# A change to a kernel

A Trainium2 kernel in raw Bass. Each change is traced through the code before it is run; then its result is given, and at the end why.

## The inputs

From the reference program:

~~~python
kernel_name = 'mk_decoder_postln_d2_seqx_r8_7eb2ee'
~~~

The reference program's inputs, by name, type and shape:

~~~text
x: float32 [8, 128, 256]
ctx_2048: float32 [8, 128, 256]
mask_Bx1xSxS_fk0: float32 [8, 1, 128, 128]
L0_attn_w_qkv: float32 [3072, 256]
L0_attn_w_out: float32 [256, 2048]
L0_attn_q_norm_w: float32 [64]
L0_attn_k_norm_w: float32 [64]
L0_xattn_Wq: float32 [256, 256]
L0_xattn_Wk: float32 [256, 256]
L0_xattn_Wv: float32 [256, 256]
L0_xattn_Wo: float32 [256, 256]
L0_xattn_gate: float32 [1, 32, 1, 1]
L0_ffn_gate_w: float32 [16, 256]
L0_ffn_w_gate: float32 [16, 176, 256]
L0_ffn_w_up: float32 [16, 176, 256]
L0_ffn_w_down: float32 [16, 256, 176]
L1_attn_W_qkv: float32 [768, 256]
L1_attn_b_qkv: float32 [768]
L1_attn_W_out: float32 [256, 256]
L1_attn_b_out: float32 [256]
L1_xattn_Wq: float32 [256, 256]
L1_xattn_bq: float32 [256]
L1_xattn_Wkv: float32 [256, 512]
L1_xattn_bkv: float32 [512]
L1_xattn_Wp: float32 [256, 256]
L1_xattn_bp: float32 [256]
L1_ffn_gate_w: float32 [256, 768]
L1_ffn_up_w: float32 [256, 768]
L1_ffn_down_w: float32 [768, 256]
L1_ffn_gate_scale: float32 [768]
L1_ffn_up_scale: float32 [768]
L1_ffn_down_scale: float32 [256]
~~~

## The kernel

This version passes the check below. Parts that the changes do not touch are left out, as marked.

~~~python
from contextlib import ExitStack
import numpy as np
import concourse.bass as bass
from concourse import mybir
F32 = mybir.dt.float32
BF16 = mybir.dt.bfloat16
FP8 = mybir.dt.float8e4
U32 = mybir.dt.uint32
I16 = mybir.dt.int16
FP16 = mybir.dt.float16
ALU = mybir.AluOpType
ACT = mybir.ActivationFunctionType
X = mybir.AxisListType.X
REDUCE_ABSMAX = bass.bass_isa.ReduceOp.absmax
P = 128
TILES = 8
D = 256
KD = D // P
H0, KV0, HD0 = 32, 8, 64
HX, HDX = 32, 8
H1, HD1 = 16, 16
E, F, TOPK = 16, 176, 6
EF = E * F
FB = EF // P
I1 = 768
IB = I1 // P
PAD = 32
STK = 64
GH = 4
# ... lines 30 to 33 left out
HB = [3] * 6 + [4]
HB0 = [sum(HB[:j]) for j in range(len(HB))]
# ... lines 36 to 39 left out
WIDE = 128
GX = HX // GH
G1 = H1 // GH
class Order:
    def __init__(self, keys):
        self.at = {key: n for n, key in enumerate(keys)}
        self.count = len(keys)
# ... lines 47 to 53 stand in the diff
    return [(kind, b if kind == "x" else b + 1, 2 * i + j) for kind, i in MIXED
            if (b >= 0 if kind == "x" else b < LAST) for j in range(2)]
# ... lines 56 to 72 stand in the diff
def transposes0():
    keys = [("k0", 0, 0), ("k0", 0, 1)] + [("q0", 0, j) for j in range(4)]
# ... lines 75 to 91 stand in the diff
                    keys.append(("qk", n, *j))
                elif what == "kT":
                    keys += [("k0", m, 0), ("k0", m, 1)]
                elif what == "qT":
                    keys.append(("q0", m, *j))
    return keys
def projections0():
# ... lines 99 to 113 stand in the diff
def norms0():
    keys = []
    for b in range(-1, TILES):
        keys += [("x2", b)] if b >= 0 else []
        keys += [("x1", b + 1)] if b < LAST else []
        keys += [("x3", b)] if b >= 0 else []
    return keys
T0, P0, NORMS0 = Order(transposes0()), Order(projections0()), Order(norms0())
GROUPS0 = [group for b in range(-1, TILES) for group in phase(b)]
G0 = Order(GROUPS0)
LANES, XINS = 2, 3
# ... lines 125 to 130 left out
HT = TILES // 2
# ... lines 132 to 136 left out
    keys = []
# ... lines 138 to 148 left out
    keys = []
# ... lines 150 to 156 left out
PIECE = 512
# ... lines 158 to 169 left out
    at, end = e * F, (e + 1) * F
# ... lines 171 to 175 left out
        self.proj = sem(f"proj{name}")
        self.proj_taken = sem(f"proj_taken{name}")
        self.trans = sem(f"trans{name}")
        self.trans_taken = sem(f"trans_taken{name}")
        self.scores = sem(f"scores{name}")
# ... lines 181 to 188 left out
        self.res, self.stats, self.mean_var, self.rstd = res, stats, mean_var, rstd
# ... lines 190 to 197 left out
        self.att, self.attT, self.x4T, self.q2, self.stack, self.max2 = att, attT, x4T, q2, stack, max2
        self.x6 = x6
        self.stored = sem(f"stored_lane{i}")
def decoder(nc, a, mid, keys_dram, values_dram, out, debug=6):
    ctx = ExitStack()
    with ctx:
# ... lines 204 to 207 left out
        def sem(name):
            return ctx.enter_context(nc.semaphore(name))
        w_qkv0 = sb("w_qkv0", [P, KD, (H0 + 2 * KV0) * HD0])
        w_out0 = sb("w_out0", [P, H0 * HD0 // P, D])
# ... lines 212 to 216 left out
        w_down = w_moe[:, 2 * KD * EF:3 * KD * EF].rearrange("p (k n) -> p k n", k=FB)
# ... lines 218 to 271 left out
        w_kv2 = over.take(KD, 2 * D)
# ... lines 273 to 276 left out
        kf, kq, r1, r2 = (over.take(D) for _ in range(4))
# ... lines 278 to 280 left out
        xin = sb("xin", [P, D])
        xinT = sb("xinT", [P, KD, P])
        ctxT = sb("ctxT", [P, KD, P])
        mask_in = sb("mask_in", [P, P])
        xa, xb, xc = (sb(n, [P, D]) for n in ("xa", "xb", "xc"))
        xaT, xbT = (sb(n, [P, KD, P]) for n in ("xaT", "xbT"))
        xT = {0: xinT, 1: xaT, 2: xbT}
        res = sb("res", [P, D])
        stats = sb("stats", [P, 6])
        mean_var = sb("mean_var", [P, 2])
        rstd = sb("rstd", [P, 1])
        carrier = sb("carrier", [P, 1])
        big = sb("big", [P, 2 * HX * PAD])
        bigT = sb("bigT", [P, FB, P])
# ... lines 295 to 299 left out
        akT = sb("akT", [P, KV0, P])
# ... lines 301 to 309 left out
        heads_words = w_out0[:].rearrange("p a b -> p (a b)")
        q0T = heads_words[:, 0:16 * P].rearrange("p (a b) -> p a b", a=16)
        k0T = heads_words[:, 16 * P:24 * P].rearrange("p (a b) -> p a b", a=8)
        qk_pad = big[:, 0:2 * HX * PAD].rearrange("p (h d) -> p h d", d=PAD)
# ... lines 314 to 319 stand in the diff
        oT = squares
        o_back = ropes[:, 0:2, :]
# ... lines 322 to 328 left out
        ps_o = ps("ps_o", [P, 2, 512])
# ... lines 330 to 334 left out
        ps_d = ps_o[:, 0, :]
# ... lines 336 to 339 left out
        def hT_block(k):
            return hT[:, k % 6, :] if k < HB0[6] else probsT[:, 0, (k - HB0[6]) * P:(k - HB0[6] + 1) * P]
# ... lines 342 to 345 left out
        ld_kv2 = sem("ld_kv2")
# ... lines 347 to 352 left out
        ld_out0 = sem("ld_out0")
# ... lines 354 to 365 left out
        squared = sem("squared")
        msq = sem("msq")
# ... lines 368 to 373 stand in the diff
        o_read = sem("o_read")
        logit_max = sem("logit_max")
# ... lines 376 to 379 left out
        downed = sem("downed")
        mid_stored = sem("mid_stored")
        L0, L1 = Layer(sem, "0", T0, P0), Layer(sem, "1", T1, P1)
        N0 = Norms(sem, "0", res, stats, mean_var, rstd)
# ... lines 384 to 410 left out
        def flat(ap):
            return ap.rearrange("p a b -> p (a b)")
        def region(t):
            return Region(t[:].rearrange("p a b -> p (a b)"))
        freed, outs, keys, dups = region(w_out0), region(w_outx), region(akT), Region(kdup[:].rearrange(
            "p a b c -> p (a b c)"))
# ... lines 417 to 458 left out
        def _(sp):
# ... lines 460 to 471 left out
            sp.dma_start(xin[:], a["x"][0]).then_inc(ld_xin, 16)
            sp.dma_start(ctxT[:], a["ctxT"][0]).then_inc(ld_ctx, 16)
            sp.dma_start(mask_in[:], a["mask"][0]).then_inc(ld_mask, 16)
            for t, src in ((w_router[:], two("wT_router")), (w_gu, two("wT_gu")),
                           (w_down, a["wT_down"].rearrange("(k p) n -> p k n", p=P))):
                sp.dma_start(t, src).then_inc(ld_w["moe"], 16)
            sp.sem_inc(mid_stored, 16)
            sp.sem_inc(keys_stored, 16)
            sp.sem_inc(values_stored, 16)
            for b in range(-1, TILES):
                n, m = b + 1, b + 2
                if n < TILES:
                    if b >= 0:
                        sp.wait_ge(L0.masked, n * GX)
                        sp.dma_start(mask_in[:], a["mask"][n]).then_inc(ld_mask, 16)
                    sp.wait_ge(L0.scores, G0.done(0, ("a", n, KV0 - 1)))
                    sp.dma_start(w_out0[:], a["wT_out0"].rearrange("(k p) n -> p k n", p=P)).then_inc(ld_out0, 16)
                if m < TILES:
                    if b < 0:
                        sp.wait_ge(L0.proj, P0.done(0, ("v", 0)))
                        sp.dma_start(xinT[:], a["xT"][1]).then_inc(ld_xT, 16)
# ... lines 493 to 499 stand in the diff
                                   (w_out1, two("wT_out1")), (w_q2, two("L1_xattn_Wq")), (w_p2, two("L1_xattn_Wp")),
                                   (b_out1, row("L1_attn_b_out", D)), (b_q2, row("L1_xattn_bq", D)),
                                   (b_p2, row("L1_xattn_bp", D)), (s_down1, row("L1_ffn_down_scale", D))):
                        sp.dma_start(t, src).then_inc(ld_w["l1"], 16)
                if n < TILES:
                    sp.wait_ge(L0.proj_taken, P0.done(0, ("v2", n)))
                    sp.dma_start(values_dram[n], value_tile).then_inc(values_stored, 16)
                if m < TILES:
                    sp.dma_start(ctxT[:], a["ctxT"][m]).then_inc(ld_ctx, 16)
                if m + 1 < TILES:
                    sp.wait_ge(L0.proj, P0.done(0, ("v", m)))
                    sp.dma_start(xinT[:], a["xT"][m + 1]).then_inc(ld_xT, 16)
                if n < TILES:
                    sp.wait_ge(L0.trans_taken, T0.done(0, ("c", n, 1)))
                    sp.dma_start(keys_dram[n], key_stackT).then_inc(keys_stored, 16)
                if 0 <= b < LAST:
                    sp.wait_ge(N0.x_ready, NORMS0.done(0, ("x3", b)))
                    sp.dma_start(mid[b], xc[:]).then_inc(mid_stored, 16)
# ... lines 518 to 593 left out
        def _(act):
# ... lines 595 to 604 left out
            def evac(L, key, dst, n=512):
                act.wait_ge(L.trans, L.t.done(0, key))
                src = ps_t[:, L.t.at[key] % 2, 0:n]
                nc.scalar.activation(dst, src.bitcast(BF16) if dst.dtype == BF16 else src, ACT.Copy)\
                    .then_inc(L.trans_taken, 1)
            def sums_evac(b, n):
                act.wait_ge(L0.summed, G0.done(0, ("x", b, 4 * n + 3)))
                if n >= 2:
                    act.wait_ge(L0.trans, T0.done(0, ("b", b, n - 2)))
                nc.scalar.activation(oT[:, n % 2, :], ps_o[:, 0, :], ACT.Copy).then_inc(oT_ready, 1)
            def back_evac(b, n):
# ... lines 616 to 621 stand in the diff
                    for n, at in sets.items():
                        if s == at + 1:
# ... lines 624 to 629 stand in the diff
                            act.wait_ge(L0.summed, at - 1)
                        evac(L0, ("p", *groups[s - 2]), probsT[:, at % 2, :])
                    if s < len(groups):
                        at = G0.at[groups[s]]
# ... lines 634 to 638 left out
            def square(t, c):
                key = (PROJ[c], t)
                act.wait_ge(L0.proj, P0.done(0, key))
                if c >= 2:
                    act.wait_ge(msq, t * 5 + c - 1)
                nc.scalar.activation(squares[:, c % 2, :], ps_p[:, P0.at[key] % 2, :], ACT.Square)\
# ... lines 645 to 651 stand in the diff
                evac(L0, ("q0", t, j), flat(q0T[:, 4 * j:4 * j + 4, :]))
# ... lines 653 to 672 stand in the diff
                                         bias=router[:, 0, 0:1], accum_out=router[:, 0, 1:2]).then_inc(logit_exp, 1)
                for e in range(E):
                    if own:
# ... lines 676 to 680 left out
                    for what, *j in beside_expert(b, e, AFTER):
                        if what in PROJ[:5]:
                            square(m, PROJ.index(what))
                        elif what == "kT":
# ... lines 685 to 693 stand in the diff
                            evac(L0, ("qk", n, j[0]), flat(qkT[:, 4 * j[0]:4 * j[0] + 4, :]))
                        elif what == "h":
                            if 2 <= j[0] < 6:
                                act.wait_ge(downed, b * (len(HB) - 1) + j[0] - 1)
                            evac(L0, ("h", b, j[0]), hT_batch(j[0]), HB[j[0]] * P)
# ... lines 699 to 787 left out
        def _(dve):
# ... lines 789 to 809 left out
            def link(ins):
                links[0] += 1
                ins.then_inc(L0.chain, 1)
                dve.wait_ge(L0.chain, links[0])
            def carry_wait():
# ... lines 815 to 834 stand in the diff
                now, ahead = groups[s] if s < len(groups) else None, groups[s - 1] if s else None
                def scores_of(at):
                    return heads(score_bank(at), GH)
                if now:
                    at = G0.at[now]
                    p = heads(probs[:, at % 4, :], GH)
                    dve.wait_ge(L0.scores, at + 1)
                    if is_masked(now):
                        if at >= 4:
                            dve.wait_ge(L0.trans, T0.done(0, ("p", *GROUPS0[at - 4])))
                        nc.vector.tensor_tensor(p, scores_of(at), mask_in[:].unsqueeze(1).broadcast_to([P, GH, P]),
                                                ALU.add).then_inc(L0.masked, 1)
                if ahead:
                    last = G0.at[ahead]
                    q = heads(probs[:, last % 4, :], GH)
                    if not is_masked(ahead) and last >= 4:
                        dve.wait_ge(L0.trans, T0.done(0, ("p", *GROUPS0[last - 4])))
                    dve.wait_ge(L0.maxed, last + 1)
                    nc.vector.tensor_tensor(q, q if is_masked(ahead) else scores_of(last),
                                            row_max[:, last % 4, :].unsqueeze(2).broadcast_to([P, GH, P]),
                                            ALU.subtract).then_inc(L0.shifted, 1)
                if now:
                    if is_masked(now):
                        dve.wait_ge(L0.masked, now[1] * GX + now[2] + 1)
# ... lines 859 to 861 left out
            def rotate(t, c):
                table, key = rope_k if c == 0 else rope_q, (PROJ[c], t)
# ... lines 864 to 869 stand in the diff
                    dve.wait_ge(L0.proj_taken, P0.done(0, (PROJ[c - 1], t)))
                nc.vector.tensor_tensor(t1, src, table[:, 0, :].unsqueeze(1).broadcast_to([P, 8, HD0]), ALU.mult)
                nc.vector.tensor_tensor(t2[:, :, 0:half], src[:, :, half:HD0],
                                        table[:, 1, 0:half].unsqueeze(1).broadcast_to([P, 8, half]), ALU.mult)
                link(nc.vector.tensor_tensor(t2[:, :, half:HD0], src[:, :, 0:half],
                                             table[:, 1, half:HD0].unsqueeze(1).broadcast_to([P, 8, half]),
                                             ALU.mult))
                nc.vector.tensor_tensor(t1, t1, t2, ALU.add).then_inc(L0.proj_taken, 1)
# ... lines 878 to 882 left out
            def scale_heads(t, c):
# ... lines 884 to 890 stand in the diff
                    nc.vector.tensor_tensor(kdup[:, :, 0, :], t1, r, ALU.mult)
                    nc.vector.tensor_tensor(kdup[:, :, 1, :], t1, r, ALU.mult).then_inc(normed, 1)
                else:
                    nc.vector.tensor_tensor(heads(big[:, 512 * (c - 1):512 * c], 8), t1, r, ALU.mult)\
                        .then_inc(normed, 1)
            def take(key, dst, n):
                dve.wait_ge(L0.proj, P0.done(0, key))
                nc.vector.tensor_copy(dst, heads(bank(L0, key, n * dst.shape[-1]), n)).then_inc(L0.proj_taken, 1)
            def out0_norm(t, g):
                dve.wait_ge(L0.summed, G0.done(0, ("a", t, g)))
                o = heads(ps_o[:, 1, :], GH)
                if g >= 2:
                    dve.wait_ge(out0_ready, t * KV0 + g - 1)
                r = recips0[:, g % 2, :]
                link(nc.vector.reciprocal(r, o[:, :, HD0]))
                nc.vector.tensor_tensor(heads(big[:, 512 * (g // 2):512 * (g // 2 + 1)], 8)[:, g % 2::2, :],
                                        o[:, :, 0:HD0], r.unsqueeze(2).broadcast_to([P, GH, HD0]), ALU.mult)\
                    .then_inc(out0_ready, 1)
            def sums_taken(b, n):
                h0, dst = 16 * (n % 2), (att if n < 2 else res)[:]
                dve.wait_ge(L0.trans_taken, T0.done(0, ("b", b, n)))
# ... lines 912 to 914 left out
                dst = dst[:, HDX * h0:HDX * (h0 + 16)].rearrange("p (i j d) -> p j i d", i=4, j=4)
# ... lines 916 to 920 left out
            def heads_phase(b):
                groups, sets = phase(b), set_steps(b)
                for s in range(len(groups) + 4):
                    if s >= 4 and groups[s - 4][0] == "a":
# ... lines 925 to 930 stand in the diff
            def rotate_x(n):
                hh = HDX // 2
                dve.wait_ge(L0.proj, P0.done(0, ("qkx", n)))
                src = bank(L0, ("qkx", n)).rearrange("p (s h d) -> p s h d", s=2, h=HX)
                t1 = ropes[:, 0, :].rearrange("p (s h d) -> p s h d", s=2, h=HX)
                t2 = ropes[:, 1, :].rearrange("p (s h d) -> p s h d", s=2, h=HX)
                for s in range(2):
# ... lines 938 to 941 left out
                    ins = nc.vector.tensor_tensor(t2[:, s, :, hh:HDX], src[:, s, :, 0:hh], rope_x[:, 1, s, hh:HDX]
                                                  .unsqueeze(1).broadcast_to([P, HX, hh]), ALU.mult)
                ins.then_inc(L0.proj_taken, 1)
                dve.wait_ge(L0.proj_taken, P0.done(0, ("qkx", n)))
                nc.vector.tensor_tensor(qk_pad[:, :, 0:HDX], heads(ropes[:, 0, :], 2 * HX),
                                        heads(ropes[:, 1, :], 2 * HX), ALU.add).then_inc(qkx_ready, 1)
            def context_bias(n, what):
                dve.wait_ge(ld_kv2, 16 * 2)
                if what == "kf":
                    dve.wait_ge(L0.proj, P0.done(0, ("k2", n)))
                    nc.vector.tensor_tensor(kf, bank(L0, ("k2", n), D), b_kv2[:, 0:D], ALU.add)\
                        .then_inc(L0.proj_taken, 1)
                else:
                    dve.wait_ge(L0.proj, P0.done(0, ("v2", n)))
                    dve.wait_ge(values_stored, n * 16 + 16)
                    nc.vector.tensor_tensor(value_tile, bank(L0, ("v2", n), D), b_kv2[:, D:2 * D], ALU.add)\
                        .then_inc(L0.proj_taken, 1)
# ... lines 959 to 1006 left out
            def round_fp8(name, j):
                src, dst = {"gate": (ffn_gate, w_gate1), "up": (ffn_up, w_up1), "down": (ffn_down, w_down1)}[name]
                src = src[:, j * PIECE:(j + 1) * PIECE]
                dst = flat(dst)[:, j * PIECE:(j + 1) * PIECE]
                f8a, f8b = round_low.bitcast(FP8)[:, 0:PIECE], round_high.bitcast(FP8)[:, 0:PIECE]
                if j == 0:
                    dve.wait_ge(ld_w["down1" if name == "down" else "ffn"], 16 if name == "down" else 16 * 2)
# ... lines 1014 to 1020 left out
            def beside_experts(b):
                n, m = b + 1, b + 2
                own, following = b >= 0, n < TILES
                if own:
                    sums_taken(b, 2)
                if following:
                    take(("ck", n), ak_pad[:, :, 0:HDX], HX)
                    take(("cv", n), avx[:, :, 0:HDX], HX)
                if own:
# ... lines 1030 to 1042 stand in the diff
                    if own:
                        g, u = ps_e[e % XB][:, 0:F], ps_e[e % XB][:, F:2 * F]
# ... lines 1045 to 1047 left out
                        for at, end in segments(e):
                            if at >= RING:
                                dve.wait_ge(L0.trans, T0.done(0, ("h", b, ((end - 1) % RING) // (3 * P))))
                            ins = nc.vector.scalar_tensor_tensor(
                                hid[:, at % RING:(end - 1) % RING + 1], t[:, at - e * F:end - e * F],
                                router[:, 6, e:e + 1], u[:, at - e * F:end - e * F], ALU.mult, ALU.mult)
                        ins.then_inc(hidden, 1)
# ... lines 1055 to 1062 stand in the diff
                            take(("vx", n), vx[:, :, 0:HDX], HX)
                        elif what == "r":
                            rotate(m, j[0])
                        elif what == "s":
                            scale_heads(m, j[0])
                        elif what == "v":
                            take(("v", m), v0[:, :, 0:HD0], KV0)
                    if b == LAST and e == E - 4:
                        for lane in lanes:
                            step(nc.vector.memset(lane.stack, 0.0))
                    if b == LAST and e == E - 2:
# ... lines 1074 to 1082 stand in the diff
                if c >= 1:
                    scale_heads(0, c - 1)
            take(("v", 0), v0[:, :, 0:HD0], KV0)
# ... lines 1086 to 1091 stand in the diff
                ins.then_inc(L1.chain, 1)
                return marks[0]
            def until(m):
                dve.wait_ge(L1.chain, m)
            def link1(ins):
                until(mark(ins))
            dve.wait_ge(ld_w["l1"], 16 * 9)
            def norm_in(N, t, key, add, scale=None, more=None):
                res, stats, mean_var = (x[t % LANES] for x in (N.res, N.stats, N.mean_var))
# ... lines 1101 to 1106 left out
                else:
                    dve.wait_ge(L1.proj, L1.p.done(0, (key, t)))
                    nc.vector.tensor_tensor(res, bank(L1, (key, t), D), add if scale is None else scale, op)\
                        .then_inc(L1.proj_taken, 1)
                    dve.wait_ge(L1.proj_taken, L1.p.done(0, (key, t)))
# ... lines 1112 to 1121 left out
            def shift_pair(s, pair):
                for G in (G1 * s + 2 * pair, G1 * s + 2 * pair + 1):
                    psum, m = heads(ps_s[:, G % 2, :], GH), row_max[:, G % 4, :]
# ... lines 1125 to 1141 left out
            def add_bias(p, i):
                lane, name = lane_of(p), ("q1", "k1", "v1")[i]
                dst = lane.v[:, :, 0:HD1] if i == 2 else lane.qk_pad[:, H1 * i:H1 * (i + 1), 0:HD1]
# ... lines 1145 to 1147 left out
            def queries(q):
                lane, q2s = lane_of(q), q2ss[:, q]
                q2 = lane.q2
                dve.wait_ge(L1.proj, L1.p.done(0, ("q2", q)))
                nc.vector.tensor_tensor(q2, bank(L1, ("q2", q), D), b_q2, ALU.add).then_inc(L1.proj_taken, 1)
# ... lines 1153 to 1162 left out
                for part in range(3):
                    ins = nc.vector.tensor_copy(lane.stack[:, :, 16 * part:16 * part + 16], heads(q2, H1))
# ... lines 1165 to 1296 left out
        def _(pe):
# ... lines 1298 to 1300 left out
            def project(L, key, xTi, w, col, width, kk=None):
                n, last = L.p.at[key], w.shape[1]
                kk = range(last) if kk is None else kk
                if n >= 2 and kk[0] == 0:
                    pe.wait_ge(L.proj_taken, L.p.done(0, key) - 2)
                for k in kk:
                    ins = nc.tensor.matmul(ps_p[:, n % 2, 0:width], xTi[:, k, :], w[:, k, col:col + width],
                                           start=(k == 0), stop=(k == last - 1))
                if kk[-1] == last - 1:
                    ins.then_inc(L.proj, 1)
            def transpose(L, key, src, nblocks, bf=False, fill=0, ready=None):
                t = L.t.at[key]
                if t >= 2:
                    pe.wait_ge(L.trans_taken, L.t.done(0, key) - 2)
                dense(ps_t[:, t % 2, :], fill)
                if ready:
                    pe.wait_ge(*ready)
                dst = ps_t[:, t % 2, :].bitcast(BF16) if bf else ps_t[:, t % 2, :]
                for i in range(nblocks):
                    ins = nc.tensor.transpose(dst[:, i * P:(i + 1) * P], src(i), ident_b[:] if bf else ident[:])
                ins.then_inc(L.trans, 1)
            def taken(L, key):
                pe.wait_ge(L.trans_taken, L.t.done(0, key))
# ... lines 1324 to 1327 left out
            def pair_scores(first):
# ... lines 1329 to 1340 left out
                for i in range(GH):
                    for j in range(2):
# ... lines 1343 to 1350 left out
                        ins = nc.tensor.matmul(score_bank(at + j)[:, i * P:(i + 1) * P], q, k, start=kind == "x",
# ... lines 1352 to 1354 left out
            def group_sum(L, b, g, dst, v):
                pe.wait_ge(L.trans_taken, L.t.done(0, ("p", g)))
                for i in range(GH):
                    ins = nc.tensor.matmul(dst(i), probsT[:, g % 2, i * P:(i + 1) * P], v(i), start=True, stop=True)
                ins.then_inc(L.summed, 1)
            def head_sums(group):
# ... lines 1361 to 1368 left out
                for i in range(GH):
                    turned_probs = probsT[:, at % 2, i * P:(i + 1) * P]
                    if kind == "a":
                        ins = nc.tensor.matmul(ps_o[:, 1, i * WIDE:(i + 1) * WIDE], turned_probs,
                                               wide(v0_wide, head0(g, i) // 4, HD0 + 1), start=True, stop=True)
                    else:
                        ins = nc.tensor.matmul(ps_o[PAD * i:PAD * i + HDX + 1, 0, g % 4 * P:(g % 4 + 1) * P],
                                               (vx if g < GX else avx)[:, headx(g % GX, i), :], turned_probs,
                                               start=True, stop=True)
                ins.then_inc(L0.summed, 1)
            def wide(ap, n, w):
                return ap[:, n * w:n * w + WIDE]
            def x_transpose(key, x):
                transpose(L0, key, lambda k: x[:, k * P:(k + 1) * P], KD,
                          ready=(N0.x_ready, NORMS0.done(0, key)))
            def padded(ap, first):
                return ap[:, first:first + 4, :].rearrange("p a b -> p (a b)")
# ... lines 1386 to 1394 left out
            def q0_transposes(t, j):
                pe.wait_ge(normed, t * 5 + j + 2)
                transpose(L0, ("q0", t, j), lambda i: big[:, (4 * j + i) * P:(4 * j + i + 1) * P], 4)
# ... lines 1398 to 1420 stand in the diff
                    for n, last in sets.items():
                        if s == last + 3:
                            sums_back(b, n)
# ... lines 1424 to 1438 stand in the diff
                if own:
# ... lines 1440 to 1462 stand in the diff
                    x_transpose(("x2", b), xb)
                    taken(L0, ("x2", b))
                    pe.wait_ge(ld_w["moe"], 16 * 3)
                    project(L0, ("logits", b), xT[2], w_router, 0, E)
                for e in range(E):
# ... lines 1468 to 1473 stand in the diff
                                                   stop=(k == KD - 1))
                        ins.then_inc(gate_up, 1)
                    for what, *j in beside_expert(b, e, AFTER):
                        if what in PROJ:
                            project_in(m, what)
                        elif what == "kT":
# ... lines 1480 to 1489 stand in the diff
                            taken(L0, ("x1", n))
# ... lines 1491 to 1501 stand in the diff
                        elif what == "h":
                            pe.wait_ge(hidden, b * E + h_ready(j[0]) + 1)
# ... lines 1504 to 1514 stand in the diff
                                transpose(L0, ("c", n, half), lambda i: key_stack[:, 8 * half + 2 * i:8 * half + 2 * i + 2]
                                          .rearrange("p a b -> p (a b)"), 4, bf=True)
            dense(ps_o[:, 0, :], 1)
# ... lines 1518 to 1524 left out
            project_in(0, "q3")
# ... lines 1526 to 1528 left out
            q0_transposes(0, 3)
# ... lines 1530 to 1535 stand in the diff
            def turn(key, n, src, nblocks, bf=False):
                transpose(L1, (key, n), src, nblocks, bf=bf)
            def turned(key, n):
                pe.wait_ge(L1.trans_taken, L1.t.done(0, (key, n)))
            def causal_scores(s, pair):
# ... lines 1541 to 1546 left out
                for n in range(GH):
                    for j in range(2):
                        g = 2 * pair + j
                        rows, at = slice(PAD * g, PAD * g + HD1), head1(g, n) // 4
                        ins = nc.tensor.matmul(ps_s[:, j, n * P:(n + 1) * P], lane.qkT[rows, at, :],
                                               lane.qkT[rows, 4 + at, :], start=False, stop=n == GH - 1)
                        if n == GH - 1:
                            ins.then_inc(L1.scores, 1)
# ... lines 1555 to 1741 left out
    arrays["ctxT"] = tiles_T(g["ctx_2048"])
# ... lines 1743 to 1761 left out
    keys = nc.dram_tensor("keys", (TILES, P, H1 // 2, P), BF16, kind="Internal").ap()
# ... lines 1763 to 1772 left out
~~~

## The check

Each version is built for the chip and then run in the instruction-level simulator with its race detector on. The run must end, and the outputs must be finite and agree with the reference within bounds. A version can fail by a data race, a semaphore race, a deadlock, NaN or inf, wrong values, a read of memory that it has not written, or a refusal by the build. The simulator fills memory that was never written with NaN and refuses most reads of bytes that still belong to an earlier tile. The race detector takes semaphore waits and drains, with what follows from them, as order. Queue order serves between TensorE's matmuls and transposes, except in the row-tile case below; on another engine it does not order a compute instruction's write after an earlier compute instruction's read, whatever the distance. It also counts as data races, when nothing orders them, two engines on one PSUM bank and 32-partition quadrant, reads included; two matmuls from different row tiles of one tiling mode into one bank and quadrant; and two Pool instructions in which different Q7 cores both read or both write the same 16 partitions, the cores being counted from each operand's start partition. A wait on an engine's compute instruction covers its earlier compute instructions. Most reads of SBUF or PSUM bytes last written under another tensor's name are refused, padding included.

## Change 1, to the kernel above

~~~diff
--- before.py
+++ after.py
@@ -47,7 +47,7 @@
         assert len(self.at) == self.count
     def done(self, tile, key):
         return self.at[key] + 1
-MIXED = [("x", 0), ("a", 0), ("x", 1), ("x", 2), ("a", 1), ("x", 3), ("x", 4), ("a", 2), ("x", 5), ("a", 3), ("x", 6),
+MIXED = [("x", 0), ("a", 0), ("x", 1), ("a", 1), ("x", 2), ("a", 2), ("x", 3), ("a", 3), ("x", 4), ("x", 5), ("x", 6),
          ("x", 7)]
 LAST = TILES - 1
 def phase(b):
@@ -56,17 +56,20 @@
 def set_steps(b):
     groups = phase(b)
     return {n: groups.index(("x", b, 4 * n + 3)) + 3 for n in range(4)} if b >= 0 else {}
-AFTER = {0: [("ak",), ("k2",)], 1: [("x1",)], 2: [("qkx",)], 3: [("vx",)], 4: [("v2",), ("h", 0)], 5: [("d", 0)],
-         6: [("qk", 0), ("qk", 1)], 7: [("qk", 2), ("qk", 3), ("h", 1)], 8: [("k",), ("d", 1)], 9: [("q0",), ("h", 2)],
-         10: [("d", 2), ("q1",)], 11: [("kT",), ("h", 3)], 12: [("d", 3), ("qT", 0), ("q2",)], 13: [("h", 4)],
-         14: [("d", 4), ("qT", 1), ("q3",)],
-         15: [("h", 5), ("v",), ("d", 5), ("qT", 2), ("h", 6), ("c",), ("d", 6), ("qT", 3)]}
-AFTER_DVE = {0: [("kf",)], 3: [("rx",)], 4: [("vx",)], 5: [("vt",)], 6: [("x", 0)], 7: [("x", 1)], 8: [("x", 2)],
-             9: [("r", 0), ("x", 3)], 10: [("r", 1), ("s", 0)], 11: [("r", 2), ("s", 1)], 12: [("x", 4)],
-             13: [("r", 3), ("s", 2)], 14: [("x", 5)], 15: [("r", 4), ("s", 3), ("v",), ("s", 4)]}
+O0_AT = {16: 0, 17: 1, 18: 2, 24: 3}
+OUT0_AT = {s: range(2 * s - 40, 2 * s - 38) for s in range(20, 26)}
+AFTER = {0: [("x1",)], 1: [("qkx",)], 2: [("vx",)], 3: [("k",), ("qk", 0), ("qk", 1)],
+         4: [("qk", 2), ("qk", 3), ("h", 0)], 5: [("q0",), ("d", 0)], 6: [("q1",), ("h", 1)], 7: [("kT",), ("d", 1)],
+         8: [("q2",), ("h", 2), ("qT", 0)], 9: [("d", 2)], 10: [("q3",), ("h", 3), ("qT", 1)], 11: [("d", 3)],
+         12: [("v",), ("h", 4), ("qT", 2)], 13: [("d", 4)], 14: [("qT", 3)],
+         15: [("h", 5), ("d", 5), ("c",), ("h", 6)]}
+AFTER_DVE = {1: [("rx",)], 2: [("vx",)], 3: [("r", 0)], 4: [("s", 0), ("x", 0)], 5: [("r", 1)],
+             6: [("s", 1), ("x", 1)], 7: [("r", 2)], 8: [("s", 2), ("x", 2)], 9: [("r", 3)],
+             10: [("s", 3), ("x", 3)], 11: [("r", 4)], 12: [("s", 4), ("x", 4)], 13: [("v",)], 14: [("x", 5)]}
 PROJ = ["k", "q0", "q1", "q2", "q3", "v"]
-FILL_FROM = 20
 OWN, NEXT_BUT_ONE = ("h", "d"), ("k", "q0", "q1", "q2", "q3", "v", "kT", "qT", "r", "s")
+def mixed(b):
+    return 0 <= b < LAST
 def beside_expert(b, e, table):
     return [(what, *j) for what, *j in table.get(e, [])
             if (b >= 0 if what in OWN else b + 2 < TILES if what in NEXT_BUT_ONE else b + 1 < TILES)]
@@ -75,17 +78,21 @@
     for b in range(-1, TILES):
         groups, n, m = phase(b), b + 1, b + 2
         for s in range(len(groups) + 3):
+            if mixed(b) and s in O0_AT:
+                keys.append(("o0", n, O0_AT[s]))
             if 2 <= s < len(groups) + 2:
                 keys.append(("p", *groups[s - 2]))
             keys += [("b", b, j) for j, at in set_steps(b).items() if at + 3 == s]
-        o0 = [("o0", n, j) for j in range(4)] if n < TILES else []
-        keys += o0[:2] + ([("b", b, 3)] if b >= 0 else []) + o0[2:] + ([("ox", b), ("x2", b)] if b >= 0 else [])
+        keys += [("o0", n, j) for j in range(4)] if b < 0 else []
+        keys += [("b", b, 3), ("ox", b)] if b >= 0 else []
+        keys += [("ak", n, 0), ("ak", n, 1)] if n < TILES else []
+        keys += [("x2", b)] if b >= 0 else []
         for e in range(E):
             for what, *j in beside_expert(b, e, AFTER):
                 if what == "h":
                     keys.append(("h", b, *j))
-                elif what in ("ak", "c"):
-                    keys += [(what, n, 0), (what, n, 1)]
+                elif what == "c":
+                    keys += [("c", n, 0), ("c", n, 1)]
                 elif what == "x1":
                     keys.append(("x1", n))
                 elif what == "qk":
@@ -99,15 +106,15 @@
     keys = [(key, 0) for key in PROJ]
     for b in range(-1, TILES):
         n, m = b + 1, b + 2
-        keys += [("ck", n), ("cv", n)] if n < TILES else []
+        keys += [("ck", n), ("cv", n), ("k2", n)] if n < TILES else []
         keys += [("outx", b)] if b >= 0 else []
-        keys += [("out0", n)] if n < TILES else []
+        keys += [("v2", n)] if n < TILES else []
         keys += [("logits", b)] if b >= 0 else []
         for e in range(E):
             for what, *j in beside_expert(b, e, AFTER):
                 if what in PROJ:
                     keys.append((what, m))
-                elif what in ("k2", "qkx", "vx", "v2"):
+                elif what in ("qkx", "vx"):
                     keys.append((what, n))
         keys += [("down", b)] if b >= 0 else []
     return keys
@@ -314,6 +321,7 @@
         qkT = bigT[:, 0:16, :]
         ak_pad = kdup[:].rearrange("p a b c -> p (a b c)").rearrange("p (h d) -> p h d", d=PAD)
         vx, avx = (w[:, 0:HX * (HDX + 1)].rearrange("p (h d) -> p h d", h=HX) for w in (vx_wide, avx_wide))
+        o0T = [bigT[:, 8:12, :], bigT[:, 12:16, :], bigT[:, 16:20, :], bigT[:, 0:4, :]]
         att = sb("att", [P, D])
         attT = sb("attT", [P, KD, P])
         router = sb("router", [P, 7, 20])
@@ -368,6 +376,8 @@
         rmsed = sem("rmsed")
         normed = sem("normed")
         out0_ready = sem("out0_ready")
+        out0_done = sem("out0_done")
+        out0_taken = sem("out0_taken")
         heads_x = sem("heads_x")
         qkx_ready = sem("qkx_ready")
         oT_ready = sem("oT_ready")
@@ -493,7 +503,7 @@
                     sp.wait_ge(N0.x_ready, NORMS0.done(0, ("x1", n)))
                     sp.dma_start(xin[:], a["x"][m]).then_inc(ld_xin, 16)
                 if n == LAST:
-                    sp.wait_ge(L0.proj, P0.done(0, ("out0", LAST)))
+                    sp.wait_ge(out0_done, TILES)
                     for t, src in ((ffn_gate, "L1_ffn_gate_w"), (ffn_up, "L1_ffn_up_w")):
                         sp.dma_start(t.rearrange("p (k n) -> p k n", k=KD), two(src)).then_inc(ld_w["ffn"], 16)
                     for t, src in ((w_qkv1, two("wT_qkv1")), (b_qkv1, row("L1_attn_b_qkv", 3 * D)),
@@ -616,6 +626,10 @@
                 if n >= 2:
                     act.wait_ge(o_read, b * 4 + n - 1)
                 evac(L0, ("b", b, n), o_back[:, n % 2, :])
+            def o0_evac(b, j):
+                if mixed(b):
+                    act.wait_ge(L0.scores, G0.done(0, ("x", b, 2 * GX - 1 if j == 3 else GX - 1)))
+                evac(L0, ("o0", b + 1, j), flat(o0T[j]))
             def heads_phase(b):
                 groups, sets = phase(b), set_steps(b)
                 for s in range(len(groups) + 2):
@@ -624,6 +638,8 @@
                             sums_evac(b, n)
                         if s == at + 4:
                             back_evac(b, n)
+                    if mixed(b) and s in O0_AT:
+                        o0_evac(b, O0_AT[s])
                     if s >= 2:
                         at = G0.at[groups[s - 2]]
                         if at >= 2:
@@ -645,7 +661,7 @@
                     .then_inc(squared, 1)
             def k0_evac(t):
                 if t:
-                    act.wait_ge(L0.proj, P0.done(0, ("out0", t - 1)))
+                    act.wait_ge(out0_done, t)
                 for j in range(2):
                     evac(L0, ("k0", t, j), flat(k0T[:, 4 * j:4 * j + 4, :]))
             def q0_evac(t, j):
@@ -653,20 +669,18 @@
             def beside_experts(b):
                 n, m = b + 1, b + 2
                 own, following = b >= 0, n < TILES
-                def o0_evac(j):
-                    evac(L0, ("o0", n, j), flat(bigT[:, 4 * j:4 * j + 4, :]))
                 if own:
                     sums_evac(b, 3)
-                if following:
-                    o0_evac(0)
-                    o0_evac(1)
+                else:
+                    for j in range(4):
+                        o0_evac(b, j)
                 if own:
                     back_evac(b, 3)
+                    evac(L0, ("ox", b), flat(attT[:]), D)
                 if following:
-                    o0_evac(2)
-                    o0_evac(3)
+                    for i in range(2):
+                        evac(L0, ("ak", n, i), flat(akT[:, 4 * i:4 * i + 4, :]))
                 if own:
-                    evac(L0, ("ox", b), flat(attT[:]), D)
                     evac(L0, ("x2", b), flat(xT[2][:]), D)
                     act.wait_ge(logit_max, b + 1)
                     nc.scalar.activation(router[:, 1, 0:E], ps_p[:, P0.at["logits", b] % 2, 0:E], ACT.Exp,
@@ -685,9 +699,6 @@
                             k0_evac(m)
                         elif what == "qT":
                             q0_evac(m, j[0])
-                        elif what == "ak":
-                            for i in range(2):
-                                evac(L0, ("ak", n, i), flat(akT[:, 4 * i:4 * i + 4, :]))
                         elif what == "x1":
                             evac(L0, ("x1", n), flat(xT[1][:]), D)
                         elif what == "qk":
@@ -815,20 +826,31 @@
                 nc.vector.memset(carrier[:], 0.0)
             def bank(L, key, w=512):
                 return ps_p[:, L.p.at[key] % 2, 0:w]
-            def normalise(norm, key, src, dst, psum=None):
-                res, stats, mean_var, rstd = (t[:] for t in (N0.res, N0.stats, N0.mean_var, N0.rstd))
-                dve.wait_ge(L0.proj, P0.done(0, key))
+            def norm_start(key, src, psum=None):
+                res, stats, mean_var = N0.res[:], N0.stats[:], N0.mean_var[:]
+                if key[0] == "out0":
+                    ready, taken, at = out0_done, out0_taken, key[1] + 1
+                    psum = ps_o[:, 1, 0:D]
+                else:
+                    ready, taken, at = L0.proj, L0.proj_taken, P0.done(0, key)
+                dve.wait_ge(ready, at)
                 nc.vector.tensor_tensor(res, bank(L0, key, D) if psum is None else psum, src[:], ALU.add)\
-                    .then_inc(L0.proj_taken, 1)
-                dve.wait_ge(L0.proj_taken, P0.done(0, key))
+                    .then_inc(taken, 1)
+                dve.wait_ge(taken, at)
                 link(nc.vector.bn_stats(stats, res))
                 carry_wait()
                 link(nc.vector.bn_aggr(mean_var, stats))
                 nc.vector.tensor_scalar(mean_var[:, 1:2], mean_var[:, 1:2], LN_EPS, None, ALU.add)\
                     .then_inc(N0.varied, 1)
+            def norm_end(norm, dst):
                 dve.wait_ge(N0.rstd_ready, NORMS0.done(0, norm))
-                nc.vector.tensor_scalar(dst[:], res, mean_var[:, 0:1], rstd, ALU.subtract, ALU.mult)\
+                nc.vector.tensor_scalar(dst[:], N0.res[:], N0.mean_var[:, 0:1], N0.rstd[:], ALU.subtract, ALU.mult)\
                     .then_inc(N0.x_ready, 1)
+            def experts_norm_start(b):
+                norm_start(("down", b), xb, ps_d[:, 0:D])
+            def experts_norm_end(b):
+                dve.wait_ge(mid_stored, b * 16 + 16)
+                norm_end(("x3", b), xc)
             def is_masked(group):
                 return group[0] == "x" and group[2] < GX
             def group_step(groups, s):
@@ -864,6 +886,8 @@
                 src = heads(bank(L0, key), 8)
                 t1, t2 = heads(ropes[:, c % 2, :], 8), heads(ropes[:, 2, :], 8)
                 dve.wait_ge(squared, t * 5 + c + 1)
+                if t and c < 2:
+                    dve.wait_ge(qkx_ready, t)
                 if c >= 2:
                     dve.wait_ge(normed, t * 5 + c - 1)
                 if c >= 1:
@@ -884,7 +908,7 @@
                 dve.wait_ge(rmsed, t * 5 + c + 1)
                 dve.wait_ge(L0.proj_taken, P0.done(0, (PROJ[c], t)))
                 if t:
-                    dve.wait_ge(L0.trans, T0.done(0, ("qk", t - 1, 3)))
+                    dve.wait_ge(L0.trans, T0.done(0, ("qk", t - 1, 3) if c else ("ak", t - 1, 1)))
                 r = rms[:, c % 2, :].unsqueeze(2).broadcast_to([P, 8, HD0])
                 t1 = heads(ropes[:, c % 2, :], 8)
                 if c == 0:
@@ -925,6 +949,10 @@
                         out0_norm(*groups[s - 4][1:])
                     if s <= len(groups):
                         group_step(groups, s)
+                    if b >= 1 and s == 1:
+                        experts_norm_start(b - 1)
+                    if b >= 1 and s == 2:
+                        experts_norm_end(b - 1)
                     for n, at in sets.items():
                         if n < 2 and s == at + 6:
                             sums_taken(b, n)
@@ -1030,13 +1058,19 @@
                     sums_taken(b, 3)
                     dve.wait_ge(o_read, b * 4 + 4)
                     nc.vector.tensor_tensor(att[:], att[:], res[:], ALU.add).then_inc(heads_x, 1)
-                    normalise(("x2", b), ("outx", b), xa, xb)
+                    norm_start(("outx", b), xa)
+                if following:
+                    context_bias(n, "kf")
+                if own:
+                    norm_end(("x2", b), xb)
                 if following:
                     dve.wait_ge(ld_mask, n * 16 + 16)
                     link(nc.vector.tensor_scalar(mask_in[:], mask_in[:], float(np.finfo(np.float32).min), None,
                                                  ALU.max))
                     dve.wait_ge(ld_xin, n * 16 + 16)
-                    normalise(("x1", n), ("out0", n), xin, xa)
+                    norm_start(("out0", n), xin)
+                    context_bias(n, "vt")
+                    norm_end(("x1", n), xa)
                 if own:
                     route(b)
                 for e in range(E):
@@ -1055,8 +1089,6 @@
                     for what, *j in beside_expert(b, e, AFTER_DVE):
                         if what == "x":
                             context_keys(n, j[0])
-                        elif what in ("kf", "vt"):
-                            context_bias(n, what)
                         elif what == "rx":
                             rotate_x(n)
                         elif what == "vx":
@@ -1074,9 +1106,6 @@
                         dve.wait_ge(c_amax, 1)
                         step(nc.vector.tensor_scalar(v_scale[:], v_recip, 1.0 / 127.0, 1e-8, ALU.mult, ALU.max))
                         step(nc.vector.reciprocal(v_recip, v_scale[:]))
-                if own:
-                    dve.wait_ge(mid_stored, b * 16 + 16)
-                    normalise(("x3", b), ("down", b), xb, xc, ps_d[:, 0:D])
             for c in range(6):
                 if c < 5:
                     rotate(0, c)
@@ -1086,6 +1115,8 @@
             for b in range(-1, TILES):
                 heads_phase(b)
                 beside_experts(b)
+            experts_norm_start(LAST)
+            experts_norm_end(LAST)
             marks = [0]
             def mark(ins):
                 marks[0] += 1
@@ -1398,23 +1429,62 @@
             def sums_back(b, n):
                 transpose(L0, ("b", b, n), lambda j: oT[:, n % 2, j * P:(j + 1) * P], 4,
                           ready=(oT_ready, b * 4 + n + 1))
+            def o0_turn(n, j):
+                pe.wait_ge(out0_ready, n * KV0 + 2 * j + 2)
+                transpose(L0, ("o0", n, j), lambda i: big[:, (4 * j + i) * P:(4 * j + i + 1) * P], 4)
+            def out0(n, blocks):
+                if blocks[0] == 0:
+                    pe.wait_ge(out0_ready, n * KV0 + KV0)
+                    pe.wait_ge(ld_out0, n * 16 + 16)
+                for k in blocks:
+                    if k % 4 == 0:
+                        taken(L0, ("o0", n, k // 4))
+                    ins = nc.tensor.matmul(ps_o[:, 1, 0:D], o0T[k // 4][:, k % 4, :], w_out0[:, k, :], start=(k == 0),
+                                           stop=(k == 15))
+                if k == 15:
+                    ins.then_inc(out0_done, 1)
+            def down_batch(b, j):
+                taken(L0, ("h", b, j))
+                for k in range(HB0[j], HB0[j] + HB[j]):
+                    ins = nc.tensor.matmul(ps_d[:, 0:D], hT_block(k), w_down[:, k, :], start=(k == 0),
+                                           stop=(k == FB - 1))
+                ins.then_inc(downed if k < FB - 1 else L0.proj, 1)
             def heads_phase(b):
                 groups, sets = phase(b), set_steps(b)
-                pe.wait_ge(L0.trans_taken, T0.at["p", *groups[0]])
+                if b >= 0:
+                    pe.wait_ge(L0.trans_taken, T0.done(0, ("qk", b, 3)))
+                else:
+                    taken(L0, ("q0", 0, 3))
                 if b >= 1:
                     pe.wait_ge(hidden, E * b)
                 for s in range(len(groups) + 3):
                     if s == 1:
-                        pe.wait_ge(L0.proj_taken, P0.at["ck" if b < LAST else "outx", b + 1 if b < LAST else b])
+                        if b >= 1:
+                            pe.wait_ge(L0.proj_taken, P0.at["down", b - 1])
+                        elif b == 0:
+                            pe.wait_ge(L0.proj_taken, P0.done(0, ("v", 1)))
+                        else:
+                            pe.wait_ge(L0.proj_taken, P0.done(0, ("v", 0)))
+                        if mixed(b):
+                            taken(L0, ("q0", b + 1, 3))
                     if s == 0 or s % 2 == 1 and s + 1 < len(groups):
                         pair_scores(groups[s + s % 2])
-                    if s < 2 and b >= 0:
+                    if s == 0 and b >= 1:
+                        down_batch(b - 1, len(HB) - 1)
+                    if s < 2 and b in (0, LAST):
+                        pe.wait_ge(L0.trans_taken, T0.at["p", *groups[0]])
                         dense(ps_t[:, 0, :], 3)
+                    if s == 3 and b >= 1:
+                        pe.wait_ge(L0.proj_taken, P0.done(0, ("down", b - 1)))
+                    if mixed(b) and s in O0_AT:
+                        o0_turn(b + 1, O0_AT[s])
+                    if mixed(b) and s in OUT0_AT:
+                        out0(b + 1, OUT0_AT[s])
                     if 2 <= s < len(groups) + 2:
                         group = groups[s - 2]
                         at = G0.at[group]
                         transpose(L0, ("p", *group), lambda i: probs[:, at % 4, i * P:(i + 1) * P], GH,
-                                  fill=3 if b == LAST or s - 2 >= FILL_FROM and b >= 0 else 0,
+                                  fill=3 if b == LAST else 0,
                                   ready=(L0.exped, at + 1))
                     if s >= 3:
                         head_sums(groups[s - 3])
@@ -1424,15 +1494,11 @@
             def beside_experts(b):
                 n, m = b + 1, b + 2
                 own, following = b >= 0, n < TILES
-                def o0_turn(j):
-                    pe.wait_ge(out0_ready, n * KV0 + 2 * j + 2)
-                    transpose(L0, ("o0", n, j), lambda i: big[:, (4 * j + i) * P:(4 * j + i + 1) * P], 4)
-                def out0(kk):
-                    project(L0, ("out0", n), bigT, w_out0, 0, D, kk)
                 pe.wait_ge(L0.shifted, G0.done(0, phase(b)[-1]))
+                if not own:
+                    for j in range(4):
+                        o0_turn(0, j)
                 if following:
-                    o0_turn(0)
-                    o0_turn(1)
                     pe.wait_ge(ld_w["att0"], 16 * 4)
                     pe.wait_ge(ld_ctx, n * 16 + 16)
                     project(L0, ("ck", n), ctxT, w_x, D, D)
@@ -1440,23 +1506,21 @@
                     sums_back(b, 3)
                 if following:
                     project(L0, ("cv", n), ctxT, w_x, 2 * D, D)
-                    o0_turn(2)
-                    o0_turn(3)
-                    pe.wait_ge(ld_out0, n * 16 + 16)
-                    taken(L0, ("o0", n, 3))
-                    out0(range(0, 6))
+                    out0(n, range(12 if own else 0, 16))
+                    pe.wait_ge(ld_kv2, 16 * 2)
+                    project(L0, ("k2", n), ctxT, w_kv2, 0, D)
                 if own:
                     if not following:
                         dense(ps_s[:, 0, :], 5)
                     pe.wait_ge(heads_x, b + 1)
                     transpose(L0, ("ox", b), lambda k: att[:, k * P:(k + 1) * P], KD)
-                if following:
-                    out0(range(6, 10))
-                if own:
                     taken(L0, ("ox", b))
                     project(L0, ("outx", b), attT, w_outx, 0, D)
                 if following:
-                    out0(range(10, 16))
+                    pe.wait_ge(L0.proj_taken, P0.done(0, ("ck", n)))
+                    for i in range(2):
+                        transpose(L0, ("ak", n, i), lambda q: padded(ak_pad, 16 * i + 4 * q), 4)
+                    project(L0, ("v2", n), ctxT, w_kv2, D, D)
                 if own:
                     if not following:
                         dense(ps_s[:, 0, :], 8)
@@ -1468,6 +1532,8 @@
                     if own:
                         if e >= XB:
                             pe.wait_ge(hidden, b * E + e - XB + 1)
+                        elif e == 2 and following:
+                            pe.wait_ge(out0_taken, n + 1)
                         for k in range(KD):
                             ins = nc.tensor.matmul(ps_e[e % XB][:, 0:2 * F], xT[2][:, k, :],
                                                    w_gu[:, k, 2 * F * e:2 * F * (e + 1)], start=(k == 0),
@@ -1480,10 +1546,6 @@
                             k0_transposes(m)
                         elif what == "qT":
                             q0_transposes(m, j[0])
-                        elif what == "ak":
-                            pe.wait_ge(L0.proj_taken, P0.done(0, ("ck", n)))
-                            for i in range(2):
-                                transpose(L0, ("ak", n, i), lambda q: padded(ak_pad, 16 * i + 4 * q), 4)
                         elif what == "x1":
                             x_transpose(("x1", n), xa)
                         elif what == "qkx":
@@ -1491,11 +1553,6 @@
                             project(L0, ("qkx", n), xT[1], w_x, 0, 2 * D)
                         elif what == "vx":
                             project(L0, ("vx", n), xT[1], w_x, 2 * D, D)
-                        elif what == "k2":
-                            pe.wait_ge(ld_kv2, 16 * 2)
-                            project(L0, ("k2", n), ctxT, w_kv2, 0, D)
-                        elif what == "v2":
-                            project(L0, ("v2", n), ctxT, w_kv2, D, D)
                         elif what == "qk":
                             pe.wait_ge(qkx_ready, n + 1)
                             transpose(L0, ("qk", n, j[0]), lambda i: padded(qk_pad, 16 * j[0] + 4 * i), 4)
@@ -1504,11 +1561,7 @@
                             transpose(L0, ("h", b, j[0]), lambda i: hid[:, (HB0[j[0]] + i) * P % RING:]
                                       [:, 0:P], HB[j[0]])
                         elif what == "d":
-                            taken(L0, ("h", b, j[0]))
-                            for k in range(HB0[j[0]], HB0[j[0]] + HB[j[0]]):
-                                ins = nc.tensor.matmul(ps_d[:, 0:D], hT_block(k), w_down[:, k, :], start=(k == 0),
-                                                       stop=(k == FB - 1))
-                            ins.then_inc(downed if k < FB - 1 else L0.proj, 1)
+                            down_batch(b, j[0])
                         elif what == "c":
                             pe.wait_ge(c_stack, n + 1)
                             for half in range(2):
@@ -1530,6 +1583,7 @@
             for b in range(-1, TILES):
                 heads_phase(b)
                 beside_experts(b)
+            down_batch(LAST, len(HB) - 1)
             pe.wait_ge(hidden, E * TILES)
             pe.wait_ge(L0.trans_taken, T0.count)
             pe.wait_ge(ld_w["l1"], 16 * 9)
~~~

### Trace

1. Hunks in diff order.
 - MIXED moves the "a" groups earlier. AFTER and AFTER_DVE move projections and turns; `FILL_FROM` goes; `O0_AT`, `OUT0_AT` and `mixed` come.
 - `transposes0`: "o0" moves into the mixed phase, "ak" before "x2", and "c" before "h" 6.
 - `projections0`: "k2" follows "cv", "out0" leaves, "v2" follows "outx".
 - `o0T`: four views of bigT (blocks 8:12, 12:16, 16:20, 0:4). New semaphores are `out0_done` and `out0_taken`.
 - SP: the FFN load waits on `out0_done`.
 - ACT: `o0_evac` joins the heads phase, `k0_evac` waits `out0_done`, and "ox" and "ak" evacuations move.
 - DVE: `normalise` splits into `norm_start` and `norm_end`. "kf" and "vt" move beside the norms, and the "x3" norm moves into the next heads phase. `rotate` and `scale_heads` waits change.
 - PE: out0 goes to `ps_o[:, 1, 0:D]`, the last down batch goes to the next heads phase, and the waits at s == 0, 1, 3 and e == 2 are new.

2. Group positions. A mixed phase has 24 groups. The "a" groups sit at indices 2, 3, 6, 7, 10, 11, 14, 15; x 3 at 5, x 7 at 13, x 11 at 19, x 15 at 23. So `set_steps` gives 8, 16, 22, 26.

3. Does out0 read w_out0 and o0T in time? Scores for the last "a" pair are issued at s = 13, after which SP loads w_out0. `out0` at s = 20 takes blocks 0 and 1 and waits `ld_out0`; s = 25 takes 10 and 11; `range(12 if own else 0, 16)` finishes. Each `k % 4 == 0` waits `taken(L0, ("o0", n, k // 4))`. The turns are at s = 16, 17, 18, 24, all before their use. This closes at `taken`.

4. Is bank 1 of ps_o free for out0? The last "a" sums are written at s = 18. `out0_ready, n * KV0 + KV0` makes all eight norms finish reading first. The x sums use index 0. The norm reads after `out0_done`. The expert bank at e == 2 is guarded by `out0_taken, n + 1`; which bank `ps_e[2]` is stands in left-out lines. No fault here.

5. The delayed down batch: PE at s == 0 runs `down_batch(b - 1, 6)`, reading `probsT[:, 0]` through hT_block. The first "p" evacuation waits on a later PE transpose, and a wait on an engine's compute instruction covers its earlier compute instructions. `ps_d` is bank 0; DVE reads it at s == 1, and PE waits `P0.done(0, ("down", b - 1))` at s == 3 before `head_sums` writes it. That is ordered.

6. Does ACT still reach `back_evac(b, 2)`? It needs s = 22 + 4 = 26, while the loop ends at 25. In the last phase of the passing code the same call needed s = 18 with a loop ending at 17, so a tail must exist in lines 634 to 638, which are left out. Whether that tail covers mixed phases is not shown; this stays open.

7. The order of `proj_taken`. This semaphore is a count, and P0.done turns a key into a position. So DVE must take projections in P0 order wherever it waits for its own count. New P0 positions: the six initial keys take 0 to 5. For b = -1: ck0 6, cv0 7, k2_0 8, v2_0 9, qkx0 10, vx0 11, k 12, q0 13, q1 14, q2 15, q3 16, v 17 (these last for tile 1). For b = 0: ck1 18, cv1 19, k2_1 20, outx0 21, v2_1 22.

8. DVE for b = -1: `take` ck and cv, then `context_bias(0, "kf")` takes k2. `norm_start(("out0", 0), xin)` counts on `out0_taken`, not `proj_taken`. Then "vt" takes v2, followed by rx, vx, r 0 to 4 and v. The count reaches 18, with one increment per key, which is also what PE's new wait `P0.done(0, ("v", 1))` = 18 expects at b = 0. This trip is consistent.

9. DVE for b = 0, in `beside_experts`. The order is `sums_taken(b, 2)`, take ck1 (19), take cv1 (20), `sums_taken(b, 3)`, the att add raising `heads_x`, then `norm_start(("outx", b), xa)`, and only afterwards `context_bias(n, "kf")`. In `norm_start` for outx the branch is `ready, taken, at = L0.proj, L0.proj_taken, P0.done(0, key)`, so at = 22.

10. Can that first wait pass? L0.proj must reach 22, so PE must issue ck, cv, k2 and outx. k2 waits proj_taken >= 19 (P0.done - 2 = 21 - 2): met. outx waits 22 - 2 = 20: met after cv. `heads_x` is 1, "ox" is evacuated by ACT, and L0.proj becomes 22. The wait passes and the add is issued with `.then_inc(taken, 1)`.

11. Now `dve.wait_ge(taken, at)` wants proj_taken >= 22. Contributions: 18 earlier, ck1, cv1, outx0 = 21. The missing one belongs to k2_1, raised by `nc.vector.tensor_tensor(kf, bank(L0, ("k2", n), D), ...).then_inc(L0.proj_taken, 1)`, which sits later on the same DVE stream. Could another engine raise it? The printed ACT and PE lines do not increment `proj_taken`; the keys still untaken are k2 and v2, both taken by DVE in `context_bias`, after this wait. The Trainium skill's overview page says each engine has its own instruction stream with its own program counter, synchronised by semaphores; DVE therefore cannot reach "kf" while held.

12. Does the old version have this inversion? Its P0 had ck, cv, outx, out0, logits, k2, and DVE took "kf" at e = 0 after the norms, which agreed. The new P0 puts k2 before outx while DVE takes outx first; the mismatch is new. It would also recur for b = 1 to 6. PE then stops at v2_1, which needs proj_taken >= 21 and may run, and at x2, which waits `N0.x_ready` that never comes.

13. Remaining places, briefly. `rotate` waits `qkx_ready, t` for ropes reuse: n + 1 = m = t, raised earlier on DVE. `k0_evac` waits `out0_done, t`, which counts tiles 0 to t - 1. Neither is reached at fault before b = 0's norm.

14. Weighing: the self-wait in step 11 is certain on every schedule at the first own tile (b = 0): 21 against 22. The open tail of step 6 could at most be another hang, met slightly earlier in the same phase. No race or bad read was found before that point. The forecast is a deadlock: DVE waits on a `proj_taken` increment that only its own later instruction gives.

Verdict before the run: it deadlocks (chance of passing: 4 in 100).

### Result

The version deadlocked.

~~~text
DeadlockException: Deadlock detected!
simulate(): machine quiescent with 24 timeline(s) still parked — deadlock:
  core 0 I-1111: parked on SemWait { wait: SyncWait { sync_type: semaphore, id: 148, ant_name: Some("trans0"), wait_mode: sem_ge_imm, wait_value: Some(69), wait_reg: None }, receive_overhead_ns: 8 }
  core 0 I-4243: parked on SemWait { wait: SyncWait { sync_type: semaphore, id: 147, ant_name: Some("proj_taken0"), wait_mode: sem_ge_imm, wait_value: Some(22), wait_reg: None }, receive_overhead_ns: 7 }
[cut]
~~~

## Trying a fix

Step 11 found this. I-4243 waits for `proj_taken0` to reach 22, the count for outx of tile 0, with 21 reached. I-1111, wanting `trans0` at 69, is the evacuation of ("x2", 0), 69th in T0, held behind that norm. The "kf" take must precede `norm_start`, as in P0.

~~~diff
--- before.py
+++ after.py
@@ -1059,8 +1059,8 @@
                     dve.wait_ge(o_read, b * 4 + 4)
                     nc.vector.tensor_tensor(att[:], att[:], res[:], ALU.add).then_inc(heads_x, 1)
-                    norm_start(("outx", b), xa)
                 if following:
                     context_bias(n, "kf")
                 if own:
+                    norm_start(("outx", b), xa)
                     norm_end(("x2", b), xb)
                 if following:
~~~

VectorE now takes ck, cv, k2, outx, v2 as P0 lists them, so `proj_taken` reaches 22 at the outx add. PE projects k2 before it waits for outx's input, so the new place adds no cycle. Banks, totals and the last tile are unchanged. The main risk is a fault that the deadlock hid: the expert phase, the delayed down batch and reuse behind left-out lines were not yet reached at tile 0. The printed guards there look consistent. Chance of passing: 82 in 100.

The patched version passed the check.

The run confirms that the new order of takes removes the deadlock and that no later fault remains for the check; the patched version was not run on a chip. It is a cure: DVE raises the awaited increment first. It gives up the "kf" add as work between `norm_start` and `norm_end` of x2. Swapping "outx" and "k2" in both `projections0` and PE's `beside_experts` is another place, untested. The value 21 is counted from the code, not printed by the message.

## Why change 1 failed

The deciding rule is in the code: `proj_taken` is a bare count, and a wait cannot be met by a later instruction of its own stream. Before the change "outx" preceded "k2" both in P0 and on DVE. The repair also ends a wrong release: the early outx increment met v2_1's wait for k2_1's increment. A chip would hang too; the overview page gives each engine its own program counter, synchronised only through semaphores.

The trace in hindsight. Steps 9 to 11 decided it.

Step 12 is false in "PE then stops at v2_1": that wait is for 21, already met, so PE passes v2_1 and stops at the x2 transpose. The parked wait on `trans0` would fit a stop at v2_1 as well, so the message alone does not tell the two apart. The step also left out that v2_1, at position 22, may then overwrite the unread bank 0 of k2_1, at position 20.

Step 6 rested on left-out lines. The first result settles it for b = 0: outx was projected, so PE had passed `taken(L0, ("ox", b))`, whose count needs every earlier evacuation, the back one included. Step 4 left the bank of `ps_e[2]` to left-out lines. The patched version passed with both unchanged, so neither is a fault that the check finds.

To carry over. When a change reorders keys whose positions become thresholds on one counting semaphore, list the consumer's increments in its own program order and compare them with the new key order, first where it waits on its own count.
